# A change to a kernel

A Trainium2 kernel in raw Bass. Each change is traced through the code before it is run; then its result is given, and at the end why.

## The inputs

From the reference program:

~~~python
kernel_name = 'mk_xattn_ffn_d1_seqx_r8_43a415'
~~~

The reference program's inputs, by name, type and shape:

~~~text
x: float32 [128, 64, 128]
ctx_1024: float32 [128, 64, 128]
L0_xattn_Wq: float32 [128, 128]
L0_xattn_bq: float32 [128]
L0_xattn_Wk: float32 [128, 128]
L0_xattn_bk: float32 [128]
L0_xattn_Wv: float32 [128, 128]
L0_xattn_bv: float32 [128]
L0_xattn_Wo: float32 [128, 128]
L0_xattn_bo: float32 [128]
L0_ffn_Wr: float32 [8, 128]
L0_ffn_br: float32 [8]
L0_ffn_W1: float32 [8, 512, 128]
L0_ffn_b1: float32 [8, 512]
L0_ffn_W2: float32 [8, 128, 512]
L0_ffn_b2: float32 [8, 128]
~~~

## The kernel

This version passes the check below. Parts that the changes do not touch are left out, as marked.

~~~python
import concourse.bass as bass
from concourse import mybir
from contextlib import ExitStack
import numpy as np
P = 128
D = 128
SEQ = 64
BATCH = 128
TOK = BATCH * SEQ
NT = TOK // P
GT = 4
NG = NT // GT
GW = GT * P
H = 16
DK = D // H
HP = H // 2
E = 8
F = 512
FC = F // P
CAP = TOK + P
NB = TOK // P + E
PADS = NB - TOK // P
ROWS = E * CAP + PADS * P
KR = 4
ST = 4 * GT
NS = NT // ST
RR = 8
RW = 2 * D + 4
ID = 2 * D
EPS = 1e-5
SCALE = float(1.0 / np.sqrt(np.float32(DK)))
C_ID, C_TRI, C_ONE, C_OB, C_JM, C_PREF, C_BASE, C_LIM, C_BLK, C_EPS, C_END = np.cumsum(
# ... lines 33 to 55 left out
    def __init__(self, it, r, ring):
        self.it, self.r, self.ring = it, r, ring
        self.n = it * ring + r
    def back(self, k):
        q, r = divmod(self.r - k, self.ring)
        return Step(self.it + q if q else self.it, r, self.ring)
def need(eng, sem, value):
    if not isinstance(value, int) or value > 0:
        eng.wait_ge(sem, value)
def steps(eng, first, last, ring, body, peel=0, tail=0):
    lo = -(-max(first, peel) // ring)
    hi = (last - tail) // ring
    for n in range(first, lo * ring):
        body(Step(n // ring, n % ring, ring))
    if hi - lo > 1:
        with eng.Fori(lo, hi) as it:
            for r in range(ring):
                body(Step(it, r, ring))
    else:
        hi = lo
    for n in range(hi * ring, last):
        body(Step(n // ring, n % ring, ring))
def build(nc, x, ctxT, wq, wk, wv, wo, bq, bk, bv, bo, wr, br, w1, b1, w2, b2, con, pad, ids, out):
    f32, i32 = mybir.dt.float32, mybir.dt.int32
    ALU, ACT, AX = mybir.AluOpType, mybir.ActivationFunctionType, mybir.AxisListType
    x_v = x.rearrange("(t p) d -> p t d", p=P)
    rows = nc.dram_tensor("rows", (ROWS, RW), f32).ap()
    ctx = ExitStack()
    with ctx:
        def sb(name, *shape, dt=f32):
            return ctx.enter_context(nc.sbuf_tensor(name, list(shape), dt))
        def sem(name):
            return ctx.enter_context(nc.semaphore(name))
        def sems(name, n):
            return [sem(f"{name}{i}") for i in range(n)]
        X = sb("X", P, NT, D)
        BIG = sb("BIG", P, 3 * TOK)
        QT = BIG[:, 0:TOK]
        KT = BIG[:, TOK:2 * TOK]
        V = BIG[:, 2 * TOK:3 * TOK]
        C = sb("C", P, C_END)
        ident, tri, ones = C[:, C_ID:C_ID + P], C[:, C_TRI:C_TRI + P], C[:, C_ONE:C_ONE + P]
        WQ, WK, WV, WO = (sb(n, P, D) for n in ("WQ", "WK", "WV", "WO"))
        BV, BO = sb("BV", P, D), sb("BO", P, D)
        BQK = sb("BQK", P, 2)
        WR, BR = sb("WR", P, E), sb("BR", P, E)
        STAT = sb("STAT", P, GT, 6)
        MS = sb("MS", P, 4, GT)
        MV = sb("MV", P, 2, 2, GT)
        SD = sb("SD", P, 2, GT)
        RSTD = sb("RSTD", P, GT)
        QS = sb("QS", P, KR, P)
        KJ = sb("KJ", P, KR, 2, 4, SEQ)
        KM = sb("KM", P, KR, 2, H, SEQ)
        SB = sb("SB", P, 2, H * SEQ)
        MX = sb("MX", P, 2, H)
        PT = sb("PT", P, 2, HP, P)
        XN = SB[:].rearrange("p r (t d) -> p (r t) d", d=D)[:, 0:2 * GT, :].rearrange("p (r t) d -> p r t d", r=2)
        XNT = SB[:, 1, :].rearrange("p (r w) -> p r w", r=2)
        CT = PT[:, 0].rearrange("p (r a) d -> p r (a d)", r=2)
        VP = sb("VP", P, 2, 2, HP, 32)
        RD = sb("RD", P, P)
        OT = sb("OT", P, 2, P)
        def big(at, *shape):
            n = int(np.prod(shape))
            v = BIG[:, at:at + n]
            if len(shape) == 2:
                v = v.rearrange("p (a b) -> p a b", a=shape[0])
            if len(shape) == 3:
                v = v.rearrange("p (a b c) -> p a b c", a=shape[0], b=shape[1])
            return v, at + n
        at = 0
        RG, at = big(at, NT, RW)
        X1T, at = big(at, ST * P)
        STAT2, at = big(at, ST, 6)
        MS2, at = big(at, 4, ST)
        MV2, at = big(at, 1, 2, ST)
        SD2, at = big(at, 1, ST)
        RSTD2, at = big(at, ST)
        LG, at = big(at, ST, E)
        TOP, at = big(at, ST)
        HOT, at = big(at, ST + 1, E)
        PREF, at = big(at, ST, E)
        BASE, at = big(at, E)
        POS, at = big(at, ST + 1, E)
        DEST, at = big(at, ST)
        PADR, at = big(at, RW)
        CMP, at = big(at, NB * E)
        TE, at = big(at, 6, E)
        TB, at = big(at, 4, NB)
        B1, at = big(at, E, FC)
        B2, at = big(at, E, D)
        RT, at = big(at, RR, RW)
        XT, at = big(at, 2, P)
        km = KM[:].rearrange("p r b h k -> p (r b h k)")
        W2 = km[:, E * F:2 * E * F].rearrange("p (e c d) -> p e c d", e=E, c=FC)
        HT = SB[:, 0, :].rearrange("p (r f) -> p r f", r=2)
        YO = SB[:, 1, :].rearrange("p (r d) -> p r d", r=RR)
        W1S = PT[:].rearrange("p r a b -> p (r a b)").rearrange("p (r f) -> p r f", r=4)
        assert at <= 3 * TOK
        IDS = sb("IDS", P, NT, dt=i32)
        DESTI = sb("DESTI", P, NS, ST, dt=i32)
        TABI = sb("TABI", 1, 2, NB, dt=i32)
        CNTI = sb("CNTI", 1, E, dt=i32)
        PS = ctx.enter_context(nc.psum_tensor("PS", [P, 8 * 512], f32))
        def bank(k, n=1):
            return PS[:, 512 * k:512 * (k + n)]
        con_in, con2_in, w2_in = sem("con_in"), sem("con2_in"), sem("w2_in")
        x_in, ct_in = sems("x_in", 2), sems("ct_in", 2)
        stat_done, mv_done, sd_done, rstd_done, xn_done = (sem(n) for n in ("stat_done", "mv_done", "sd_done", "rstd_done", "xn_done"))
# ... lines 166 to 174 left out
        wo_done, x1_done = sem("wo_done"), sem("x1_done")
        half_done, gap_done, half2, gap2 = (sem(n) for n in ("half_done", "gap_done", "half2", "gap2"))
        stat2, mv2, sd2, rstd2, xn2 = (sem(n) for n in ("stat2", "mv2", "sd2", "rstd2", "xn2"))
        x1c_done, id_done, xt2_done, x1t_ready = (sem(n) for n in ("x1c_done", "id_done", "xt2_done", "x1t_ready"))
        lg_done, lg_ready, top_done, eq_done, pref_done, best_done, hot_done = (
            sem(n) for n in ("lg_done", "lg_ready", "top_done", "eq_done", "pref_done", "best_done", "hot_done"))
        rank_done, base_first, pos_done, posm_done, dest_done, desti_done = (
# ... lines 182 to 184 left out
        padr_in, pads_out, pad_out = sem("padr_in"), sem("pads_out"), sem("pad_out")
        cnt_ready, tab_step, tab_ready = sem("cnt_ready"), sem("tab_step"), sem("tab_ready")
        rt_in, w1_in, y_out = sems("rt_in", RR), sems("w1_in", 4), sems("y_out", RR)
        w1_all = sem("w1_all")
        bx_done, bxt_ready, h_done, hb_done, h_ready = (sem(n) for n in ("bx_done", "bxt_ready", "h_done", "hb_done", "h_ready"))
        y_done, yx_done, yo_ready = sem("y_done"), sem("yx_done"), sem("yo_ready")
        block = ctx.enter_context(nc.Block())
        @block.sync
        def _(sp):
            for dst, src in ((C[:], con), (WQ[:], wq), (WK[:], wk), (WV[:], wv), (BQK[:, 0:1], bq),
                             (BQK[:, 1:2], bk), (WO[:], wo), (BV[:], bv), (BO[:], bo), (WR[:], wr),
                             (BR[:], br), (IDS[:], ids)):
                sp.dma_start(dst, src).then_inc(con_in, 16)
            def load_group(s):
                def go(before):
                    if before:
                        sp.wait_ge(stat_done, s.n - 1)
                    sp.dma_start(X[:, bass.ds(s.n * GT, GT), :], x_v[:, bass.ds(s.n * GT, GT), :]).then_inc(x_in[s.r], 16)
                    if before:
                        sp.wait_ge(v_done, s.n - 1)
                        sp.wait_ge(k_done, s.n - 1)
                    sp.dma_start(CT[:, s.r, :], ctxT[:, bass.ds(s.n * GW, GW)]).then_inc(ct_in[s.r], 16)
                go(not isinstance(s.n, int) or s.n >= 2)
            steps(sp, 0, NG, 2, load_group, peel=2)
            sp.wait_ge(q_kept, NG)
            sp.wait_ge(zeroed, 2)
            def spread(s):
                need(sp, s_done, s.n - KR + 1)
                sp.dma_start(QS[:, s.r, :], QT[:, bass.ds(s.n * P, P)]).then_inc(qs_in[s.r], 16)
                sp.wait_ge(kj_done, s.n + 1)
                for g in range(4):
                    r = slice(32 * g, 32 * g + 32)
                    sp.dma_start(KM[r, s.r, :, 4 * g:4 * g + 4, :], KJ[r, s.r]).then_inc(km_in[s.r], 16)
            steps(sp, 0, NT, KR, spread, peel=4)
            sp.wait_ge(s_done, NT)
            sp.dma_start(km[:, 0:E * F], w1).then_inc(w1_all, 16)
            sp.dma_start(W2, w2).then_inc(w2_in, 16)
            sp.wait_ge(vp_done, NT)
            for r in range(KR):
                sp.wait_ge(qs_in[r], 16 * (NT // KR))
            sp.dma_start(PADR[:], pad).then_inc(padr_in, 16)
            sp.dma_start(B1[:], b1).then_inc(w2_in, 16)
            sp.dma_start(B2[:], b2).then_inc(w2_in, 16)
            sp.wait_ge(padr_in, 16)
            for k in range(PADS):
                sp.dma_start(rows[E * CAP + k * P:E * CAP + (k + 1) * P, :], PADR[:]).then_inc(pads_out, 16)
            sp.wait_ge(cnt_ready, 1)
            for e in range(E // 2):
                end = sp.value_load(CNTI[0:1, e:e + 1], min_val=0, max_val=ROWS - P)
                sp.dma_start(rows[bass.ds(end, P), :], PADR[:]).then_inc(pads_out, 16)
            sp.wait_ge(tab_ready, 1)
            sp.wait_ge(w1_all, 16)
            sp.wait_ge(pads_out, 16 * (PADS + E))
            sp.wait_ge(routed, 16 * NT)
            def load_block(s):
                whole = not isinstance(s.n, int)
                if whole or s.n < NB:
                    row = sp.value_load(TABI[0:1, 0, bass.ds(s.n, 1)], min_val=0, max_val=ROWS - P)
                    need(sp, y_out[s.r], 16 * s.it)
                    sp.dma_start(RT[:, s.r, :], rows[bass.ds(row, P), :]).then_inc(rt_in[s.r], 16)
                if whole or s.n >= 3:
                    b = s.back(3)
                    ex = sp.value_load(TABI[0:1, 1, bass.ds(b.n, 1)], min_val=0, max_val=E - 1)
                    need(sp, h_done, b.n - 3)
                    sp.dma_start(W1S[:, b.r % 4, :], km[:, bass.ds(ex * F, F)]).then_inc(w1_in[b.r % 4], 16)
            steps(sp, 0, NB + 3, RR, load_block, peel=RR, tail=3)
        @block.gpsimd
        def _(pool):
            nc.gpsimd.memset(KM[:], 0.0).then_inc(zeroed, 1)
            nc.gpsimd.memset(VP[:], 0.0).then_inc(zeroed, 1)
            pool.wait_ge(bo_ready, 1)
            def add_bias(s):
                pool.wait_ge(xn_done, s.n + 1)
                g = X[:, bass.ds(s.n * GT, GT), :]
                nc.gpsimd.tensor_tensor(g, g, BO[:].unsqueeze(1).to_broadcast([P, GT, D]), ALU.add).then_inc(xb_done, 1)
            steps(pool, 0, NG, 2, add_bias)
            jmask = C[:, C_JM:C_JM + 4 * SEQ].rearrange("p (j k) -> p j k", j=4)
            pool.wait_ge(k_kept, NG)
            pool.wait_ge(v_kept, NG)
            pool.wait_ge(zeroed, 2)
            def masks(s):
                whole = not isinstance(s.n, int)
                if whole or s.n < NT:
                    need(pool, km_in[s.r], 64 * s.it)
                    for b in range(2):
                        k = KT[:, bass.ds(s.n * P + SEQ * b, SEQ)].unsqueeze(1).to_broadcast([P, 4, SEQ])
                        last = nc.gpsimd.tensor_tensor(KJ[:, s.r, b], k, jmask, ALU.mult)
                    last.then_inc(kj_done, 1)
                if whole or s.n >= 3:
                    t = s.back(3)
                    need(pool, od_done, t.n - 1)
                    for z in range(2):
                        dst = VP[:, t.r % 2].rearrange("p b (c z) m -> p (b c) z m", z=2)[:, :, z, 16 * z:16 * z + 16].rearrange("p g (r w) -> p g r w", w=DK)
                        v = V[:, bass.ds(t.n * P, P)].rearrange("p (g z w) -> p g z w", z=2, w=DK)[:, :, z, :].unsqueeze(2).to_broadcast([P, 8, 2, DK])
                        own = C[:, C_OB:C_OB + 16].rearrange("p (r w) -> p r w", w=DK).unsqueeze(1).to_broadcast([P, 8, 2, DK])
                        last = nc.gpsimd.tensor_tensor(dst, v, own, ALU.mult)
                    last.then_inc(vp_done, 1)
            steps(pool, 0, NT + 3, KR, masks, peel=8, tail=3)
            last_row, last_token = pool.to_reg(ROWS - 1), pool.to_reg(TOK - 1)
            pool.wait_ge(x1_done, NT)
            for r in range(KR):
                pool.wait_ge(qs_in[r], 16 * (NT // KR))
            nc.gpsimd.tensor_copy(RG[:, :, ID:ID + 1].bitcast(i32), IDS[:].unsqueeze(2)).then_inc(id_done, 1)
            pool.wait_ge(id_done, 1)
            def route(s):
                pool.wait_ge(dest_done, s.n + 1)
                nc.gpsimd.tensor_copy(DESTI[:, s.r, :], DEST[:]).then_inc(desti_done, 1)
                pool.wait_ge(desti_done, s.n + 1)
                pool.wait_ge(x1c_done, s.n + 1)
                pool.sem_inc(sent, 1)
                for t in range(ST):
                    at = s.n * ST + t
                    nc.gpsimd.indirect_dma_start(
                        out=rows, out_offset=bass.IndirectOffsetOnAxis(ap=DESTI[:, s.r, t:t + 1], axis=0),
                        in_=RG[:, bass.ds(at, 1), :].rearrange("p a w -> p (a w)"), in_offset=None,
                        bounds_check=last_row, oob_is_err=False).then_inc(routed, 16)
            steps(pool, 0, NS, NS, route)
            def home(s):
                pool.wait_ge(yo_ready, s.n + 1)
                pool.sem_inc(sent, 1)
                nc.gpsimd.indirect_dma_start(
                    out=out, out_offset=bass.IndirectOffsetOnAxis(ap=RT[:, s.r, ID:ID + 1].bitcast(i32), axis=0),
                    in_=YO[:, s.r, :], in_offset=None, bounds_check=last_token, oob_is_err=False).then_inc(y_out[s.r], 16)
            steps(pool, 0, NB, RR, home)
            for r in range(RR):
                pool.wait_ge(y_out[r], 16 * (NB // RR))
        @block.scalar
        def _(act):
            act.wait_ge(con_in, 16 * 12)
            def root(s, dst, src, mv, sd, rstd):
                need(act, rstd, s.n + 1 - s.ring)
                act.wait_ge(mv, s.n + 1)
                nc.scalar.activation(dst[:, s.r, :], src[:, s.r, 1, :], ACT.Sqrt, bias=C[:, C_EPS:C_EPS + 1]).then_inc(sd, 1)
            def keep(t):
                whole = not isinstance(t.n, int)
                if whole or t.n < NG:
                    root(t, SD, MV, mv_done, sd_done, rstd_done)
                if not whole and t.n < 1:
                    return
                s = t.back(1)
                act.wait_ge(xt_done, s.n + 1)
                need(act, q_done, s.n - 1)
                nc.scalar.copy(XNT[:, s.r, :], bank(s.r)).then_inc(xnt_ready, 1)
                act.wait_ge(k_done, s.n + 1)
                nc.scalar.activation(KT[:, bass.ds(s.n * GW, GW)], bank(4 + s.r), ACT.Identity, bias=BQK[:, 1:2]).then_inc(k_kept, 1)
                act.wait_ge(q_done, s.n + 1)
                nc.scalar.activation(QT[:, bass.ds(s.n * GW, GW)], bank(2 + s.r), ACT.Identity, bias=BQK[:, 0:1]).then_inc(q_kept, 1)
            steps(act, 0, NG + 1, 2, keep, peel=4, tail=1)
            def softmax(s):
                if isinstance(s.n, int) and s.n >= NT:
                    pass
                else:
                    act.wait_ge(sub_done, s.n + 1)
                    nc.scalar.activation(SB[:, s.r, :], SB[:, s.r, :], ACT.Exp, scale=SCALE).then_inc(exp_done, 1)
                if isinstance(s.n, int) and s.n < 1:
                    return
                b = s.back(1)
                act.wait_ge(pt_done, b.n + 1)
                need(act, od_done, b.n - 1)
                nc.scalar.copy(PT[:, b.r].rearrange("p a b -> p (a b)"), bank(4, 2)).then_inc(pt_ready, 1)
            steps(act, 0, NT + 1, 2, softmax, peel=4, tail=1)
            act.wait_ge(x1_done, NT)
            for r in range(KR):
                act.wait_ge(qs_in[r], 16 * (NT // KR))
            def stage3(s):
                root(s, SD2, MV2, mv2, sd2, rstd2)
                nc.scalar.copy(RG[:, bass.ds(s.n * ST, ST), D:2 * D], X[:, bass.ds(s.n * ST, ST), :]).then_inc(x1c_done, 1)
                need(act, lg_done, s.n)
                for j in range(4):
                    act.wait_ge(xt2_done, s.n * 4 + j + 1)
                    nc.scalar.copy(X1T[:, j * GW:(j + 1) * GW], bank(j)).then_inc(x1t_ready, 1)
            steps(act, 0, NS, 1, stage3, peel=1)
            def ffn(s):
                if not (isinstance(s.n, int) and s.n >= NB):
                    act.wait_ge(bx_done, s.n + 1)
                    need(act, h_done, s.n - 1)
                    nc.scalar.copy(XT[:, s.r % 2, :], bank(s.r % 2)[:, 0:P]).then_inc(bxt_ready, 1)
                if isinstance(s.n, int) and s.n < 1:
                    return
                b = s.back(1)
                act.wait_ge(hb_done, b.n + 1)
                nc.scalar.activation(HT[:, b.r % 2, :], HT[:, b.r % 2, :], ACT.Relu).then_inc(h_ready, 1)
            act.wait_ge(padr_in, 16)
            act.wait_ge(cnt_ready, 1)
            for e in range(E // 2, E):
                end = act.value_load(CNTI[0:1, e:e + 1], min_val=0, max_val=ROWS - P)
                act.dma_start(rows[bass.ds(end, P), :], PADR[:]).then_inc(pads_out, 16)
            act.wait_ge(lg_done, NS)
            steps(act, 0, NB + 1, 4, ffn, peel=4, tail=1)
        @block.vector
        def _(dve):
            dve.wait_ge(con_in, 16 * 12)
            dve.wait_ge(bo_mm, 1)
            nc.vector.tensor_tensor(BO[:], bank(0)[:, 0:D], BO[:], ALU.add).then_inc(bo_ready, 1)
            def moments(src, s, tiles, bufs, stat, half, gap, mv, done):
                n = s.n
                st, ms, mvs, _ = bufs
                need(dve, half, n)
                need(dve, mv, n)
                for t in range(tiles):
                    last = nc.vector.bn_stats(st[:, t, :], src(t))
                last.then_inc(stat, 1)
                dve.wait_ge(stat, n + 1)
                m0, m1, v0, v1 = (st[:, :, k] for k in (1, 4, 2, 5))
                nc.vector.tensor_tensor(ms[:, 0, :], m0, m1, ALU.add)
                nc.vector.tensor_tensor(ms[:, 1, :], v0, v1, ALU.add)
                nc.vector.tensor_tensor(ms[:, 2, :], m0, m1, ALU.subtract).then_inc(half, 1)
                dve.wait_ge(half, n + 1)
                need(dve, done, n + 1 - s.ring)
                nc.vector.tensor_scalar(mvs[:, s.r, 0, :], ms[:, 0, :], 0.5, None, ALU.mult)
                nc.vector.scalar_tensor_tensor(ms[:, 3, :], ms[:, 2, :], 0.25, ms[:, 2, :], ALU.mult, ALU.mult).then_inc(gap, 1)
                dve.wait_ge(gap, n + 1)
                nc.vector.scalar_tensor_tensor(mvs[:, s.r, 1, :], ms[:, 1, :], 1.0 / D, ms[:, 3, :], ALU.mult, ALU.add).then_inc(mv, 1)
            def normalise(src, dst, s, tiles, bufs, root, sd, rstd, done):
                n = s.n
                _, _, mvs, inv = bufs
                need(dve, done, n)
                dve.wait_ge(sd, n + 1)
                nc.vector.reciprocal(inv[:], root[:, s.r, :]).then_inc(rstd, 1)
                dve.wait_ge(rstd, n + 1)
                for t in range(tiles):
                    last = nc.vector.tensor_scalar(dst(t), src(t), mvs[:, s.r, 0, t:t + 1], inv[:, t:t + 1], ALU.subtract, ALU.mult)
                last.then_inc(done, 1)
            def stage1(s):
                whole = not isinstance(s.n, int)
                if whole or s.n < NG:
                    dve.wait_ge(x_in[s.r], 16 * (s.it + 1))
                    xg = X[:, bass.ds(s.n * GT, GT), :]
                    moments(lambda t: xg[:, t, :], s, GT, (STAT, MS, MV, RSTD), stat_done, half_done, gap_done, mv_done, xn_done)
                if whole or 1 <= s.n < NG + 1:
                    b = s.back(1)
                    need(dve, xt_done, b.n - 1)
                    xb = X[:, bass.ds(b.n * GT, GT), :]
                    normalise(lambda t: xb[:, t, :], lambda t: XN[:, b.r, t, :], b, GT, (STAT, MS, MV, RSTD), SD, sd_done, rstd_done, xn_done)
                if not whole and s.n < 2:
                    return
                b = s.back(2)
                dve.wait_ge(v_done, b.n + 1)
                nc.vector.tensor_copy(V[:, bass.ds(b.n * GW, GW)], bank(6 + b.r)).then_inc(v_kept, 1)
            steps(dve, 0, NG + 2, 2, stage1, peel=4, tail=2)
            def stage2(s):
                whole = not isinstance(s.n, int)
                if whole or s.n < NT:
# ... lines 428 to 433 left out
                    nc.vector.tensor_tensor(SB[:, s.r].rearrange("p (h k) -> p h k", h=H), sc,
                                            MX[:, s.r, :].unsqueeze(2).to_broadcast([P, H, SEQ]), ALU.subtract).then_inc(sub_done, 1)
                if whole or s.n >= 3:
                    b = s.back(3)
                    dve.wait_ge(wo_done, b.n + 1)
                    xt = X[:, bass.ds(b.n, 1), :].rearrange("p a d -> p (a d)")
                    nc.vector.tensor_tensor(xt, bank(6 + b.r)[:, 256:384], xt, ALU.add).then_inc(x1_done, 1)
                if whole or 2 <= s.n < NT + 2:
                    b = s.back(2)
                    need(dve, ot_ready, b.n)
                    dve.wait_ge(od_done, b.n + 1)
                    nc.vector.reciprocal(RD[:], bank(6 + b.r)[:, 128:256]).then_inc(rd_done, 1)
                    dve.wait_ge(rd_done, b.n + 1)
                    need(dve, wo_done, b.n - 1)
                    nc.vector.tensor_tensor(OT[:, b.r, :], bank(6 + b.r)[:, 0:128], RD[:], ALU.mult).then_inc(ot_ready, 1)
            dve.wait_ge(xb_done, NG)
            steps(dve, 0, NT + 3, 2, stage2, peel=4, tail=3)
# ... lines 451 to 455 left out
            nc.vector.tensor_copy(BASE[:], C[:, C_BASE:C_BASE + E]).then_inc(base_carry, 1)
            def stage3(s):
                whole = not isinstance(s.n, int)
                bufs = (STAT2, MS2, MV2, RSTD2)
                if whole or s.n < NS:
                    xg = X[:, bass.ds(s.n * ST, ST), :]
                    moments(lambda t: xg[:, t, :], s, ST, bufs, stat2, half2, gap2, mv2, xn2)
                b = s.back(1)
                if whole or s.n >= 1:
                    need(dve, dest_done, b.n)
                    need(dve, desti_done, b.n)
                    dve.wait_ge(lg_done, b.n + 1)
                    nc.vector.tensor_tensor(LG[:], bank(5)[:, 0:ST * E].rearrange("p (t e) -> p t e", e=E),
                                            BR[:].unsqueeze(1).to_broadcast([P, ST, E]), ALU.add).then_inc(lg_ready, 1)
                    dve.wait_ge(lg_ready, b.n + 1)
                    nc.vector.tensor_reduce(TOP[:], LG[:], axis=AX.X, op=ALU.max).then_inc(top_done, 1)
                    dve.wait_ge(top_done, b.n + 1)
                    nc.vector.tensor_tensor(PREF[:], LG[:], TOP[:].unsqueeze(2).to_broadcast([P, ST, E]), ALU.is_ge).then_inc(eq_done, 1)
                    dve.wait_ge(eq_done, b.n + 1)
                    nc.vector.tensor_tensor(LG[:], PREF[:], C[:, C_PREF:C_PREF + E].unsqueeze(1).to_broadcast([P, ST, E]), ALU.mult).then_inc(pref_done, 1)
                    dve.wait_ge(pref_done, b.n + 1)
                    nc.vector.tensor_reduce(TOP[:], LG[:], axis=AX.X, op=ALU.max).then_inc(best_done, 1)
                    dve.wait_ge(best_done, b.n + 1)
                    need(dve, rank_done, b.n)
                    nc.vector.tensor_tensor(HOT[:, 0:ST, :], LG[:], TOP[:].unsqueeze(2).to_broadcast([P, ST, E]), ALU.is_ge).then_inc(hot_done, 1)
                if whole or s.n < NS:
                    xg = X[:, bass.ds(s.n * ST, ST), :]
                    rg = RG[:, bass.ds(s.n * ST, ST), :]
                    normalise(lambda t: xg[:, t, :], lambda t: rg[:, t, 0:D], s, ST, bufs, SD2, sd2, rstd2, xn2)
                if whole or s.n >= 1:
                    dve.wait_ge(rank_done, b.n + 1)
                    dve.wait_ge(base_carry, b.n + 1)
                    dve.wait_ge(hot_done, b.n + 1)
                    nc.vector.tensor_tensor(POS[:], bank(4)[:, 0:(ST + 1) * E].rearrange("p (t e) -> p t e", e=E),
                                            BASE[:].unsqueeze(1).to_broadcast([P, ST + 1, E]), ALU.add).then_inc(pos_done, 1)
                    dve.wait_ge(pos_done, b.n + 1)
                    nc.vector.tensor_copy(BASE[:], POS[:, ST, :]).then_inc(base_carry, 1)
                    nc.vector.tensor_tensor(LG[:], POS[:, 0:ST, :], HOT[:, 0:ST, :], ALU.mult).then_inc(posm_done, 1)
                    dve.wait_ge(posm_done, b.n + 1)
                    nc.vector.tensor_reduce(DEST[:], LG[:], axis=AX.X, op=ALU.add).then_inc(dest_done, 1)
# ... lines 496 to 499 left out
            def link(ins):
                made[0] += 1
                ins.then_inc(tab_step, 1)
                dve.wait_ge(tab_step, made[0])
            def row(k):
                return TE[0:1, k, :]
# ... lines 506 to 525 left out
            link(nc.vector.tensor_scalar(TB[0:1, 2, :], TB[0:1, 0, :], float(E - 1), None, ALU.min))
            nc.vector.tensor_copy(TABI[:, 1, :], TB[0:1, 2, :]).then_inc(tab_ready, 1)
            dve.wait_ge(w2_in, 48)
            dve.wait_ge(tab_ready, 1)
            def ffn(s):
                whole = not isinstance(s.n, int)
                if whole or s.n < NB:
                    ex = dve.value_load(TABI[0:1, 1, bass.ds(s.n, 1)], min_val=0, max_val=E - 1)
                    dve.wait_ge(h_done, s.n + 1)
                    need(dve, y_done, s.n - 1)
                    nc.vector.tensor_tensor(HT[:, s.r % 2, :].rearrange("p (c t) -> p c t", c=FC),
                                            bank(2 + s.r % 2).rearrange("p (c t) -> p c t", c=FC),
                                            B1[:, bass.ds(ex, 1), :].rearrange("p a c -> p (a c)").unsqueeze(2).to_broadcast([P, FC, P]),
                                            ALU.add).then_inc(hb_done, 1)
                if whole or s.n >= 1:
                    b = s.back(1)
                    exb = dve.value_load(TABI[0:1, 1, bass.ds(b.n, 1)], min_val=0, max_val=E - 1)
                    need(dve, y_out[b.r], 16 * b.it)
                    dve.wait_ge(y_done, b.n + 1)
                    nc.vector.tensor_tensor(YO[:, b.r, :], bank(4 + b.r % 2)[:, 0:D],
                                            B2[:, bass.ds(exb, 1), :].rearrange("p a c -> p (a c)"), ALU.add).then_inc(yx_done, 1)
                    dve.wait_ge(yx_done, b.n + 1)
                    nc.vector.tensor_tensor(YO[:, b.r, :], YO[:, b.r, :], RT[:, b.r, D:2 * D], ALU.add).then_inc(yo_ready, 1)
            steps(dve, 0, NB + 1, RR, ffn, peel=RR, tail=1)
        @block.tensor
        def _(pe):
            pe.wait_ge(con_in, 16 * 12)
            nc.tensor.matmul(bank(0)[:, 0:D], BV[:], WO[:], start=True, stop=True).then_inc(bo_mm, 1)
            pe.wait_ge(bo_ready, 1)
            def stage1(s):
                whole = not isinstance(s.n, int)
                pe.wait_ge(xn_done, s.n + 1)
                need(pe, xnt_ready, s.n - 1)
                for t in range(GT):
                    last = nc.tensor.transpose(bank(s.r)[:, t * P:(t + 1) * P], XN[:, s.r, t, :], ident)
                last.then_inc(xt_done, 1)
                pe.wait_ge(ct_in[s.r], 16 * (s.it + 1))
                need(pe, k_kept, s.n - 1)
                nc.tensor.matmul(bank(4 + s.r), WK[:], CT[:, s.r, :], start=True, stop=True).then_inc(k_done, 1)
                need(pe, v_kept, s.n - 1)
                for b in range(2 * GT):
                    for r in range(2):
                        h = slice(SEQ * r, SEQ * r + SEQ)
                        last = nc.tensor.matmul(bank(6 + s.r)[h, b * SEQ:(b + 1) * SEQ], CT[:, s.r, b * SEQ:(b + 1) * SEQ],
                                                WV[:, h], start=True, stop=True)
                last.then_inc(v_done, 1)
                pe.wait_ge(xnt_ready, s.n + 1)
                need(pe, q_kept, s.n - 1)
                nc.tensor.matmul(bank(2 + s.r), WQ[:], XNT[:, s.r, :], start=True, stop=True).then_inc(q_done, 1)
# ... lines 575 to 622 left out
            def stage3(s):
                whole = not isinstance(s.n, int)
                if whole or s.n >= 1:
                    b = s.back(1)
                    pe.wait_ge(hot_done, b.n + 1)
                    need(pe, pos_done, b.n)
                    sums = bank(4)[:, 0:(ST + 1) * E]
                    nc.tensor.matmul(sums, tri, HOT[:].rearrange("p t e -> p (t e)"), start=True, stop=False)
                    for t in range(ST):
                        last = nc.tensor.matmul(sums[:, (t + 1) * E:].rearrange("p (t e) -> p t e", e=E), ones,
                                                HOT[:, t:t + 1, :].to_broadcast([P, ST - t, E]), start=False, stop=t == ST - 1)
                    last.then_inc(rank_done, 1)
                if whole or s.n < NS:
                    pe.wait_ge(xn2, s.n + 1)
                    for j in range(4):
                        need(pe, x1t_ready, s.n * 4 - 3 + j)
                        for t in range(GT):
                            last = nc.tensor.transpose(bank(j)[:, t * P:(t + 1) * P], RG[:, s.n * ST + j * GT + t, 0:D], ident)
                        last.then_inc(xt2_done, 1)
                    need(pe, lg_ready, s.n)
                    for t in range(ST):
                        if t % GT == 0:
                            pe.wait_ge(x1t_ready, s.n * 4 + t // GT + 1)
                        last = nc.tensor.matmul(bank(5)[:, t * E:(t + 1) * E], X1T[:, t * P:(t + 1) * P], WR[:], start=True, stop=True)
                    last.then_inc(lg_done, 1)
            steps(pe, 0, NS + 1, NS, stage3)
            pe.wait_ge(w2_in, 48)
            pe.wait_ge(tab_ready, 1)
            def transpose_rows(s):
                whole = not isinstance(s.n, int)
                pe.wait_ge(rt_in[s.r], 16 * (s.it + 1))
                need(pe, bxt_ready, s.n - 1)
                nc.tensor.transpose(bank(s.r % 2)[:, 0:P], RT[:, s.r, 0:D], ident).then_inc(bx_done, 1)
            def ffn(s):
                whole = not isinstance(s.n, int)
                if whole or s.n < NB:
                    transpose_rows(s)
                if whole or 1 <= s.n < NB + 1:
                    b = s.back(1)
                    pe.wait_ge(bxt_ready, b.n + 1)
                    pe.wait_ge(w1_in[b.r % 4], 16 * (2 * b.it + b.r // 4 + 1))
                    need(pe, hb_done, b.n - 1)
                    for c in range(FC):
                        last = nc.tensor.matmul(bank(2 + b.r % 2)[:, c * P:(c + 1) * P], W1S[:, b.r % 4, c * P:(c + 1) * P],
                                                XT[:, b.r % 2, :], start=True, stop=True)
                    last.then_inc(h_done, 1)
                if whole or s.n >= 2:
                    b = s.back(2)
                    ex = pe.value_load(TABI[0:1, 1, bass.ds(b.n, 1)], min_val=0, max_val=E - 1)
                    pe.wait_ge(h_ready, b.n + 1)
                    need(pe, yx_done, b.n - 1)
                    for c in range(FC):
                        w = W2[:, bass.ds(ex, 1), c, :].rearrange("p a d -> p (a d)")
                        last = nc.tensor.matmul(bank(4 + b.r % 2)[:, 0:D], HT[:, b.r % 2, c * P:(c + 1) * P], w,
                                                start=c == 0, stop=c == FC - 1)
                    last.then_inc(y_done, 1)
            steps(pe, 0, NB + 2, RR, ffn, peel=RR, tail=2)
def kernel(x, ctx_1024, L0_xattn_Wq, L0_xattn_bq, L0_xattn_Wk, L0_xattn_bk, L0_xattn_Wv, L0_xattn_bv,
# ... lines 681 to 683 left out
    def lay(a):
        return np.ascontiguousarray(a)
# ... lines 686 to 703 left out
    args = [nc.dram_tensor("in_" + k, a.shape, mybir.dt.from_np(a.dtype), kind="ExternalInput").ap()
            for k, a in arrays.items()]
    out = nc.dram_tensor("out", (TOK, D), mybir.dt.float32, kind="ExternalOutput").ap()
# ... lines 707 to 710 left out
~~~

## The check

Each version is built for the chip and then run in the instruction-level simulator with its race detector on. The run must end, and the outputs must be finite and agree with the reference within bounds. A version can fail by a data race, a semaphore race, a deadlock, NaN or inf, wrong values, a read of memory that it has not written, or a refusal by the build. The simulator fills memory that was never written with NaN and refuses most reads of bytes that still belong to an earlier tile. The race detector takes semaphore waits and drains, with what follows from them, as order. Queue order serves between TensorE's matmuls and transposes, except in the row-tile case below; on another engine it does not order a compute instruction's write after an earlier compute instruction's read, whatever the distance. It also counts as data races, when nothing orders them, two engines on one PSUM bank and 32-partition quadrant, reads included; two matmuls from different row tiles of one tiling mode into one bank and quadrant; and two Pool instructions in which different Q7 cores both read or both write the same 16 partitions, the cores being counted from each operand's start partition. A wait on an engine's compute instruction covers its earlier compute instructions. Most reads of SBUF or PSUM bytes last written under another tensor's name are refused, padding included.

## Change 1, to the kernel above

~~~diff
--- before.py
+++ after.py
@@ -25,8 +25,8 @@
 ST = 4 * GT
 NS = NT // ST
 RR = 8
-RW = 2 * D + 4
-ID = 2 * D
+ID, MU, RS = D, D + 1, D + 2
+RW = D + 4
 EPS = 1e-5
 SCALE = float(1.0 / np.sqrt(np.float32(DK)))
 C_ID, C_TRI, C_ONE, C_OB, C_JM, C_PREF, C_BASE, C_LIM, C_BLK, C_EPS, C_END = np.cumsum(
@@ -88,7 +88,7 @@
             return ctx.enter_context(nc.semaphore(name))
         def sems(name, n):
             return [sem(f"{name}{i}") for i in range(n)]
-        X = sb("X", P, NT, D)
+        X = sb("X", P, NT, RW)
         BIG = sb("BIG", P, 3 * TOK)
         QT = BIG[:, 0:TOK]
         KT = BIG[:, TOK:2 * TOK]
@@ -125,13 +125,12 @@
                 v = v.rearrange("p (a b c) -> p a b c", a=shape[0], b=shape[1])
             return v, at + n
         at = 0
-        RG, at = big(at, NT, RW)
+        X1N, at = big(at, ST, D)
         X1T, at = big(at, ST * P)
         STAT2, at = big(at, ST, 6)
         MS2, at = big(at, 4, ST)
-        MV2, at = big(at, 1, 2, ST)
-        SD2, at = big(at, 1, ST)
-        RSTD2, at = big(at, ST)
+        VAR2, at = big(at, ST)
+        SD2, at = big(at, ST)
         LG, at = big(at, ST, E)
         TOP, at = big(at, ST)
         HOT, at = big(at, ST + 1, E)
@@ -146,6 +145,7 @@
         B1, at = big(at, E, FC)
         B2, at = big(at, E, D)
         RT, at = big(at, RR, RW)
+        RN, at = big(at, 4, P)
         XT, at = big(at, 2, P)
         km = KM[:].rearrange("p r b h k -> p (r b h k)")
         W2 = km[:, E * F:2 * E * F].rearrange("p (e c d) -> p e c d", e=E, c=FC)
@@ -175,7 +175,7 @@
         wo_done, x1_done = sem("wo_done"), sem("x1_done")
         half_done, gap_done, half2, gap2 = (sem(n) for n in ("half_done", "gap_done", "half2", "gap2"))
         stat2, mv2, sd2, rstd2, xn2 = (sem(n) for n in ("stat2", "mv2", "sd2", "rstd2", "xn2"))
-        x1c_done, id_done, xt2_done, x1t_ready = (sem(n) for n in ("x1c_done", "id_done", "xt2_done", "x1t_ready"))
+        id_done, xt2_done, x1t_ready = (sem(n) for n in ("id_done", "xt2_done", "x1t_ready"))
         lg_done, lg_ready, top_done, eq_done, pref_done, best_done, hot_done = (
             sem(n) for n in ("lg_done", "lg_ready", "top_done", "eq_done", "pref_done", "best_done", "hot_done"))
         rank_done, base_first, pos_done, posm_done, dest_done, desti_done = (
@@ -185,7 +185,7 @@
         padr_in, pads_out, pad_out = sem("padr_in"), sem("pads_out"), sem("pad_out")
         cnt_ready, tab_step, tab_ready = sem("cnt_ready"), sem("tab_step"), sem("tab_ready")
         rt_in, w1_in, y_out = sems("rt_in", RR), sems("w1_in", 4), sems("y_out", RR)
-        w1_all = sem("w1_all")
+        w1_all, rn_done = sem("w1_all"), sem("rn_done")
         bx_done, bxt_ready, h_done, hb_done, h_ready = (sem(n) for n in ("bx_done", "bxt_ready", "h_done", "hb_done", "h_ready"))
         y_done, yx_done, yo_ready = sem("y_done"), sem("yx_done"), sem("yo_ready")
         block = ctx.enter_context(nc.Block())
@@ -199,7 +199,7 @@
                 def go(before):
                     if before:
                         sp.wait_ge(stat_done, s.n - 1)
-                    sp.dma_start(X[:, bass.ds(s.n * GT, GT), :], x_v[:, bass.ds(s.n * GT, GT), :]).then_inc(x_in[s.r], 16)
+                    sp.dma_start(X[:, bass.ds(s.n * GT, GT), 0:D], x_v[:, bass.ds(s.n * GT, GT), :]).then_inc(x_in[s.r], 16)
                     if before:
                         sp.wait_ge(v_done, s.n - 1)
                         sp.wait_ge(k_done, s.n - 1)
@@ -233,7 +233,6 @@
                 end = sp.value_load(CNTI[0:1, e:e + 1], min_val=0, max_val=ROWS - P)
                 sp.dma_start(rows[bass.ds(end, P), :], PADR[:]).then_inc(pads_out, 16)
             sp.wait_ge(tab_ready, 1)
-            sp.wait_ge(w1_all, 16)
             sp.wait_ge(pads_out, 16 * (PADS + E))
             sp.wait_ge(routed, 16 * NT)
             def load_block(s):
@@ -242,12 +241,7 @@
                     row = sp.value_load(TABI[0:1, 0, bass.ds(s.n, 1)], min_val=0, max_val=ROWS - P)
                     need(sp, y_out[s.r], 16 * s.it)
                     sp.dma_start(RT[:, s.r, :], rows[bass.ds(row, P), :]).then_inc(rt_in[s.r], 16)
-                if whole or s.n >= 3:
-                    b = s.back(3)
-                    ex = sp.value_load(TABI[0:1, 1, bass.ds(b.n, 1)], min_val=0, max_val=E - 1)
-                    need(sp, h_done, b.n - 3)
-                    sp.dma_start(W1S[:, b.r % 4, :], km[:, bass.ds(ex * F, F)]).then_inc(w1_in[b.r % 4], 16)
-            steps(sp, 0, NB + 3, RR, load_block, peel=RR, tail=3)
+            steps(sp, 0, NB, RR, load_block, peel=RR)
         @block.gpsimd
         def _(pool):
             nc.gpsimd.memset(KM[:], 0.0).then_inc(zeroed, 1)
@@ -255,7 +249,7 @@
             pool.wait_ge(bo_ready, 1)
             def add_bias(s):
                 pool.wait_ge(xn_done, s.n + 1)
-                g = X[:, bass.ds(s.n * GT, GT), :]
+                g = X[:, bass.ds(s.n * GT, GT), 0:D]
                 nc.gpsimd.tensor_tensor(g, g, BO[:].unsqueeze(1).to_broadcast([P, GT, D]), ALU.add).then_inc(xb_done, 1)
             steps(pool, 0, NG, 2, add_bias)
             jmask = C[:, C_JM:C_JM + 4 * SEQ].rearrange("p (j k) -> p j k", j=4)
@@ -284,19 +278,17 @@
             pool.wait_ge(x1_done, NT)
             for r in range(KR):
                 pool.wait_ge(qs_in[r], 16 * (NT // KR))
-            nc.gpsimd.tensor_copy(RG[:, :, ID:ID + 1].bitcast(i32), IDS[:].unsqueeze(2)).then_inc(id_done, 1)
+            nc.gpsimd.tensor_copy(X[:, :, ID:ID + 1].bitcast(i32), IDS[:].unsqueeze(2)).then_inc(id_done, 1)
             pool.wait_ge(id_done, 1)
             def route(s):
                 pool.wait_ge(dest_done, s.n + 1)
                 nc.gpsimd.tensor_copy(DESTI[:, s.r, :], DEST[:]).then_inc(desti_done, 1)
                 pool.wait_ge(desti_done, s.n + 1)
-                pool.wait_ge(x1c_done, s.n + 1)
                 pool.sem_inc(sent, 1)
                 for t in range(ST):
-                    at = s.n * ST + t
                     nc.gpsimd.indirect_dma_start(
                         out=rows, out_offset=bass.IndirectOffsetOnAxis(ap=DESTI[:, s.r, t:t + 1], axis=0),
-                        in_=RG[:, bass.ds(at, 1), :].rearrange("p a w -> p (a w)"), in_offset=None,
+                        in_=X[:, s.n * ST + t, :], in_offset=None,
                         bounds_check=last_row, oob_is_err=False).then_inc(routed, 16)
             steps(pool, 0, NS, NS, route)
             def home(s):
@@ -314,11 +306,11 @@
             def root(s, dst, src, mv, sd, rstd):
                 need(act, rstd, s.n + 1 - s.ring)
                 act.wait_ge(mv, s.n + 1)
-                nc.scalar.activation(dst[:, s.r, :], src[:, s.r, 1, :], ACT.Sqrt, bias=C[:, C_EPS:C_EPS + 1]).then_inc(sd, 1)
+                nc.scalar.activation(dst, src, ACT.Sqrt, bias=C[:, C_EPS:C_EPS + 1]).then_inc(sd, 1)
             def keep(t):
                 whole = not isinstance(t.n, int)
                 if whole or t.n < NG:
-                    root(t, SD, MV, mv_done, sd_done, rstd_done)
+                    root(t, SD[:, t.r, :], MV[:, t.r, 1, :], mv_done, sd_done, rstd_done)
                 if not whole and t.n < 1:
                     return
                 s = t.back(1)
@@ -347,30 +339,30 @@
             for r in range(KR):
                 act.wait_ge(qs_in[r], 16 * (NT // KR))
             def stage3(s):
-                root(s, SD2, MV2, mv2, sd2, rstd2)
-                nc.scalar.copy(RG[:, bass.ds(s.n * ST, ST), D:2 * D], X[:, bass.ds(s.n * ST, ST), :]).then_inc(x1c_done, 1)
+                root(s, SD2[:], VAR2[:], mv2, sd2, rstd2)
                 need(act, lg_done, s.n)
                 for j in range(4):
                     act.wait_ge(xt2_done, s.n * 4 + j + 1)
                     nc.scalar.copy(X1T[:, j * GW:(j + 1) * GW], bank(j)).then_inc(x1t_ready, 1)
             steps(act, 0, NS, 1, stage3, peel=1)
+            act.wait_ge(w1_all, 16)
+            act.wait_ge(tab_ready, 1)
             def ffn(s):
-                if not (isinstance(s.n, int) and s.n >= NB):
-                    act.wait_ge(bx_done, s.n + 1)
-                    need(act, h_done, s.n - 1)
-                    nc.scalar.copy(XT[:, s.r % 2, :], bank(s.r % 2)[:, 0:P]).then_inc(bxt_ready, 1)
-                if isinstance(s.n, int) and s.n < 1:
-                    return
-                b = s.back(1)
-                act.wait_ge(hb_done, b.n + 1)
-                nc.scalar.activation(HT[:, b.r % 2, :], HT[:, b.r % 2, :], ACT.Relu).then_inc(h_ready, 1)
-            act.wait_ge(padr_in, 16)
-            act.wait_ge(cnt_ready, 1)
-            for e in range(E // 2, E):
-                end = act.value_load(CNTI[0:1, e:e + 1], min_val=0, max_val=ROWS - P)
-                act.dma_start(rows[bass.ds(end, P), :], PADR[:]).then_inc(pads_out, 16)
-            act.wait_ge(lg_done, NS)
-            steps(act, 0, NB + 1, 4, ffn, peel=4, tail=1)
+                whole = not isinstance(s.n, int)
+                if whole or s.n < NB:
+                    ex = act.value_load(TABI[0:1, 1, bass.ds(s.n, 1)], min_val=0, max_val=E - 1)
+                    need(act, h_done, s.n - 3)
+                    act.dma_start(W1S[:, s.r % 4, :], km[:, bass.ds(ex * F, F)]).then_inc(w1_in[s.r % 4], 16)
+                if whole or 1 <= s.n < NB + 1:
+                    b = s.back(1)
+                    act.wait_ge(bx_done, b.n + 1)
+                    need(act, h_done, b.n - 1)
+                    nc.scalar.copy(XT[:, b.r % 2, :], bank(b.r % 2)[:, 0:P]).then_inc(bxt_ready, 1)
+                if whole or s.n >= 2:
+                    b = s.back(2)
+                    act.wait_ge(hb_done, b.n + 1)
+                    nc.scalar.activation(HT[:, b.r % 2, :], HT[:, b.r % 2, :], ACT.Relu).then_inc(h_ready, 1)
+            steps(act, 0, NB + 2, RR, ffn, peel=RR, tail=2)
         @block.vector
         def _(dve):
             dve.wait_ge(con_in, 16 * 12)
@@ -378,7 +370,7 @@
             nc.vector.tensor_tensor(BO[:], bank(0)[:, 0:D], BO[:], ALU.add).then_inc(bo_ready, 1)
             def moments(src, s, tiles, bufs, stat, half, gap, mv, done):
                 n = s.n
-                st, ms, mvs, _ = bufs
+                st, ms, mean, var = bufs
                 need(dve, half, n)
                 need(dve, mv, n)
                 for t in range(tiles):
@@ -391,31 +383,30 @@
                 nc.vector.tensor_tensor(ms[:, 2, :], m0, m1, ALU.subtract).then_inc(half, 1)
                 dve.wait_ge(half, n + 1)
                 need(dve, done, n + 1 - s.ring)
-                nc.vector.tensor_scalar(mvs[:, s.r, 0, :], ms[:, 0, :], 0.5, None, ALU.mult)
+                nc.vector.tensor_scalar(mean, ms[:, 0, :], 0.5, None, ALU.mult)
                 nc.vector.scalar_tensor_tensor(ms[:, 3, :], ms[:, 2, :], 0.25, ms[:, 2, :], ALU.mult, ALU.mult).then_inc(gap, 1)
                 dve.wait_ge(gap, n + 1)
-                nc.vector.scalar_tensor_tensor(mvs[:, s.r, 1, :], ms[:, 1, :], 1.0 / D, ms[:, 3, :], ALU.mult, ALU.add).then_inc(mv, 1)
-            def normalise(src, dst, s, tiles, bufs, root, sd, rstd, done):
+                nc.vector.scalar_tensor_tensor(var, ms[:, 1, :], 1.0 / D, ms[:, 3, :], ALU.mult, ALU.add).then_inc(mv, 1)
+            def normalise(src, dst, s, tiles, mean, inv, root, sd, rstd, done):
                 n = s.n
-                _, _, mvs, inv = bufs
                 need(dve, done, n)
                 dve.wait_ge(sd, n + 1)
-                nc.vector.reciprocal(inv[:], root[:, s.r, :]).then_inc(rstd, 1)
+                nc.vector.reciprocal(inv, root).then_inc(rstd, 1)
                 dve.wait_ge(rstd, n + 1)
                 for t in range(tiles):
-                    last = nc.vector.tensor_scalar(dst(t), src(t), mvs[:, s.r, 0, t:t + 1], inv[:, t:t + 1], ALU.subtract, ALU.mult)
+                    last = nc.vector.tensor_scalar(dst(t), src(t), mean[:, t:t + 1], inv[:, t:t + 1], ALU.subtract, ALU.mult)
                 last.then_inc(done, 1)
             def stage1(s):
                 whole = not isinstance(s.n, int)
                 if whole or s.n < NG:
                     dve.wait_ge(x_in[s.r], 16 * (s.it + 1))
-                    xg = X[:, bass.ds(s.n * GT, GT), :]
-                    moments(lambda t: xg[:, t, :], s, GT, (STAT, MS, MV, RSTD), stat_done, half_done, gap_done, mv_done, xn_done)
+                    xg = X[:, bass.ds(s.n * GT, GT), 0:D]
+                    moments(lambda t: xg[:, t, :], s, GT, (STAT, MS, MV[:, s.r, 0, :], MV[:, s.r, 1, :]), stat_done, half_done, gap_done, mv_done, xn_done)
                 if whole or 1 <= s.n < NG + 1:
                     b = s.back(1)
                     need(dve, xt_done, b.n - 1)
-                    xb = X[:, bass.ds(b.n * GT, GT), :]
-                    normalise(lambda t: xb[:, t, :], lambda t: XN[:, b.r, t, :], b, GT, (STAT, MS, MV, RSTD), SD, sd_done, rstd_done, xn_done)
+                    xb = X[:, bass.ds(b.n * GT, GT), 0:D]
+                    normalise(lambda t: xb[:, t, :], lambda t: XN[:, b.r, t, :], b, GT, MV[:, b.r, 0, :], RSTD[:], SD[:, b.r, :], sd_done, rstd_done, xn_done)
                 if not whole and s.n < 2:
                     return
                 b = s.back(2)
@@ -436,7 +427,7 @@
                 if whole or s.n >= 3:
                     b = s.back(3)
                     dve.wait_ge(wo_done, b.n + 1)
-                    xt = X[:, bass.ds(b.n, 1), :].rearrange("p a d -> p (a d)")
+                    xt = X[:, bass.ds(b.n, 1), 0:D].rearrange("p a d -> p (a d)")
                     nc.vector.tensor_tensor(xt, bank(6 + b.r)[:, 256:384], xt, ALU.add).then_inc(x1_done, 1)
                 if whole or 2 <= s.n < NT + 2:
                     b = s.back(2)
@@ -456,10 +447,9 @@
             nc.vector.tensor_copy(BASE[:], C[:, C_BASE:C_BASE + E]).then_inc(base_carry, 1)
             def stage3(s):
                 whole = not isinstance(s.n, int)
-                bufs = (STAT2, MS2, MV2, RSTD2)
                 if whole or s.n < NS:
                     xg = X[:, bass.ds(s.n * ST, ST), :]
-                    moments(lambda t: xg[:, t, :], s, ST, bufs, stat2, half2, gap2, mv2, xn2)
+                    moments(lambda t: xg[:, t, 0:D], s, ST, (STAT2, MS2, xg[:, :, MU], VAR2[:]), stat2, half2, gap2, mv2, xn2)
                 b = s.back(1)
                 if whole or s.n >= 1:
                     need(dve, dest_done, b.n)
@@ -480,8 +470,8 @@
                     nc.vector.tensor_tensor(HOT[:, 0:ST, :], LG[:], TOP[:].unsqueeze(2).to_broadcast([P, ST, E]), ALU.is_ge).then_inc(hot_done, 1)
                 if whole or s.n < NS:
                     xg = X[:, bass.ds(s.n * ST, ST), :]
-                    rg = RG[:, bass.ds(s.n * ST, ST), :]
-                    normalise(lambda t: xg[:, t, :], lambda t: rg[:, t, 0:D], s, ST, bufs, SD2, sd2, rstd2, xn2)
+                    need(dve, xt2_done, 4 * s.n)
+                    normalise(lambda t: xg[:, t, 0:D], lambda t: X1N[:, t, :], s, ST, xg[:, :, MU], xg[:, :, RS], SD2[:], sd2, rstd2, xn2)
                 if whole or s.n >= 1:
                     dve.wait_ge(rank_done, b.n + 1)
                     dve.wait_ge(base_carry, b.n + 1)
@@ -530,23 +520,29 @@
             def ffn(s):
                 whole = not isinstance(s.n, int)
                 if whole or s.n < NB:
-                    ex = dve.value_load(TABI[0:1, 1, bass.ds(s.n, 1)], min_val=0, max_val=E - 1)
-                    dve.wait_ge(h_done, s.n + 1)
-                    need(dve, y_done, s.n - 1)
-                    nc.vector.tensor_tensor(HT[:, s.r % 2, :].rearrange("p (c t) -> p c t", c=FC),
-                                            bank(2 + s.r % 2).rearrange("p (c t) -> p c t", c=FC),
+                    need(dve, bx_done, s.n - 3)
+                    dve.wait_ge(rt_in[s.r], 16 * (s.it + 1))
+                    nc.vector.tensor_scalar(RN[:, s.r % 4, :], RT[:, s.r, 0:D], RT[:, s.r, MU:MU + 1], RT[:, s.r, RS:RS + 1],
+                                            ALU.subtract, ALU.mult).then_inc(rn_done, 1)
+                if whole or 2 <= s.n < NB + 2:
+                    b = s.back(2)
+                    ex = dve.value_load(TABI[0:1, 1, bass.ds(b.n, 1)], min_val=0, max_val=E - 1)
+                    dve.wait_ge(h_done, b.n + 1)
+                    need(dve, y_done, b.n - 1)
+                    nc.vector.tensor_tensor(HT[:, b.r % 2, :].rearrange("p (c t) -> p c t", c=FC),
+                                            bank(2 + b.r % 2).rearrange("p (c t) -> p c t", c=FC),
                                             B1[:, bass.ds(ex, 1), :].rearrange("p a c -> p (a c)").unsqueeze(2).to_broadcast([P, FC, P]),
                                             ALU.add).then_inc(hb_done, 1)
-                if whole or s.n >= 1:
-                    b = s.back(1)
+                if whole or s.n >= 3:
+                    b = s.back(3)
                     exb = dve.value_load(TABI[0:1, 1, bass.ds(b.n, 1)], min_val=0, max_val=E - 1)
                     need(dve, y_out[b.r], 16 * b.it)
                     dve.wait_ge(y_done, b.n + 1)
                     nc.vector.tensor_tensor(YO[:, b.r, :], bank(4 + b.r % 2)[:, 0:D],
                                             B2[:, bass.ds(exb, 1), :].rearrange("p a c -> p (a c)"), ALU.add).then_inc(yx_done, 1)
                     dve.wait_ge(yx_done, b.n + 1)
-                    nc.vector.tensor_tensor(YO[:, b.r, :], YO[:, b.r, :], RT[:, b.r, D:2 * D], ALU.add).then_inc(yo_ready, 1)
-            steps(dve, 0, NB + 1, RR, ffn, peel=RR, tail=1)
+                    nc.vector.tensor_tensor(YO[:, b.r, :], YO[:, b.r, :], RT[:, b.r, 0:D], ALU.add).then_inc(yo_ready, 1)
+            steps(dve, 0, NB + 3, RR, ffn, peel=RR, tail=3)
         @block.tensor
         def _(pe):
             pe.wait_ge(con_in, 16 * 12)
@@ -637,7 +633,7 @@
                     for j in range(4):
                         need(pe, x1t_ready, s.n * 4 - 3 + j)
                         for t in range(GT):
-                            last = nc.tensor.transpose(bank(j)[:, t * P:(t + 1) * P], RG[:, s.n * ST + j * GT + t, 0:D], ident)
+                            last = nc.tensor.transpose(bank(j)[:, t * P:(t + 1) * P], X1N[:, j * GT + t, :], ident)
                         last.then_inc(xt2_done, 1)
                     need(pe, lg_ready, s.n)
                     for t in range(ST):
@@ -650,9 +646,9 @@
             pe.wait_ge(tab_ready, 1)
             def transpose_rows(s):
                 whole = not isinstance(s.n, int)
-                pe.wait_ge(rt_in[s.r], 16 * (s.it + 1))
+                pe.wait_ge(rn_done, s.n + 1)
                 need(pe, bxt_ready, s.n - 1)
-                nc.tensor.transpose(bank(s.r % 2)[:, 0:P], RT[:, s.r, 0:D], ident).then_inc(bx_done, 1)
+                nc.tensor.transpose(bank(s.r % 2)[:, 0:P], RN[:, s.r % 4, :], ident).then_inc(bx_done, 1)
             def ffn(s):
                 whole = not isinstance(s.n, int)
                 if whole or s.n < NB:
~~~

### Trace

**Step 1. Hunks in order.**
- Constants: `RW` goes from 260 to 132 words; `ID, MU, RS` become columns 128, 129 and 130.
- `X` becomes [P, 64, 132].
- BIG carve: `RG`, `MV2` and `RSTD2` go; `X1N`, `VAR2` and `RN` come.
- Semaphores: `x1c_done` goes, `rn_done` comes.
- sp: the x load goes to columns 0:D. The wait on `w1_all` and the W1S load leave `load_block`, whose `steps` now ends at NB.
- pool: bias on 0:D, ids into `X[:, :, ID]`, and `route` sends X rows.
- act: `root` takes views, and `stage3` loses the residual copy. `ffn` gains the W1S load. The four-trip `pads_out` loop and the waits on `padr_in`, `cnt_ready` and `lg_done` are removed.
- dve: mean and 1/sd go into X columns, normalised rows into `X1N`. In `ffn` a normalise into `RN` is added, with bias and output one trip later.
- pe: transposes read `X1N` and `RN`.

**Step 2. Space.**
X grows by 64·4·4 = 1024 bytes per partition. The larger printed tensors are X 33792, BIG 98304, KM 32768, and KJ, SB and PT at 8192 each. The size of C is left out (constants), so no exact total can be formed, but the growth is small. Inside BIG the carve shrinks: X1N 2048 words replaces RG's 16640, and RN adds 512, so `assert at <= 3 * TOK` holds easily.

**Step 3. Stage 3 statistics, n = 0, 1, 3.**
Can `VAR2` be overwritten while act reads it? At n = 1 dve writes it after `normalise` of trip 0, which did `dve.wait_ge(sd, n + 1)` with sd2 ≥ 1, so act's read was finished. `SD2` is rewritten by act only after `need(act, rstd, s.n + 1 - s.ring)`, that is rstd2 ≥ 1 at n = 1. The mean column is written before `gap` and read after sd2. RS is written with `.then_inc(rstd, 1)` and read after `dve.wait_ge(rstd, n + 1)`. Each buffer has its wait.

**Step 4. X1N, a single buffer.**
`need(dve, xt2_done, 4 * s.n)` makes trip 1 wait for 4 and trip 3 for 12. PE makes four increments per group, after reading all of `X1N`. Could that lock? PE's transposes of group n-1 need xn2 ≥ n, already issued by dve in trip n-1, and x1t_ready from act, which needs lg_done of earlier groups only. No cycle arises.

**Step 5. Route.**
`in_=X[:, s.n * ST + t, :]` needs MU and RS of group n. `route` waits `dest_done, s.n + 1`. That increment comes in dve's trip n+1, after normalise n, and a wait on an engine's compute instruction covers its earlier compute instructions. `steps(pool, 0, NS, NS, route)` has hi - lo = 1 and unrolls, so the index is an integer. IDs are waited by `id_done`, and columns 0:D by `x1_done`.
Columns sent are 0 to 131. Writers: 0:D x load, bias and residual; 128 pool; 129 and 130 dve. Who writes column 131? No printed line does, and untouched left-out lines were written for an X only 128 wide. The DMA therefore moves four never-written bytes per token into `rows` and later into `RT[:, r, 131]`. No compute reads that column: dve takes 0:D, MU and RS, and `home` takes ID. RG's spare columns lay in BIG, which QT, KT and V had written, so this exposure is new. It is a possible G, or E, if a copy of fill bytes is refused.

**Step 6. W1S moved to act.**
Trip 0 loads block 0 into slot 0. Trip 4 refills slot 0 after h_done ≥ 1, so block 0's matmuls are done. Trip 1 copies block 0's transpose, and trip 2 applies its Relu. PE waits `16 * (2 * b.it + b.r // 4 + 1)`: block 0 waits 16, block 4 waits 32, block 8 waits 48, which matches two loads per slot per ring trip. `act.wait_ge(w1_all, 16)` and `tab_ready` come first. Act's trip 4 needs h 0, which needs bxt 0 from act's trip 1: earlier in the queue, no cycle.

**Step 7. RN.**
Slot s % 4 at trip 4 waits bx_done ≥ 1, so the transpose of block 0 has read slot 0. PE waits `rn_done, s.n + 1`. The two pointer scalars, MU and RS, are SBUF columns of one dtype, legal on VectorE. dve bias at trip 2 takes block 0 and output at trip 3 takes block 0; `steps` ends at NB + 3 with tail 3, so the last block 71 is output at trip 74.

**Step 8. The pad counter, after the removed act loop.**
Waiter, in sp: `sp.wait_ge(pads_out, 16 * (PADS + E))`. NB = 72, PADS = 72 - 64 = 8, E = 8, so the value is 256.
Increments remaining:
- `for k in range(PADS)` gives 8 × 16 = 128.
- `for e in range(E // 2)` in sp, which the diff leaves as is, gives 4 × 16 = 64.
- act's `for e in range(E // 2, E)` gave 4 × 16 = 64 and is deleted.

Before the change 128 + 64 + 64 = 256 met the wait exactly. Now the printed total is 192. Do other lines supply 64? No added line touches `pads_out`. The exact count in the passing code leaves no role for an unseen increment in the left-out parts of stage2, the vector lines or the PE lines. The Trainium skill page on DMA says that a DMA raises its semaphore to its increment on completion, here 16 each, so twelve DMAs cannot reach 256.

**Step 9. What the stall does.**
sp never reaches `load_block`, so `rt_in` stays 0. dve's `ffn` trip 0 stops at `dve.wait_ge(rt_in[s.r], 16 * (s.it + 1))`. PE stops at `rn_done` ≥ 1, act at `bx_done` ≥ 1 in trip 1, and pool's `home` at `yo_ready` ≥ 1. No engine left can raise `pads_out`. The pad rows of experts 4 to 7 also go unwritten, but no block is read to show it.

**Step 10. Weighing.**
Two findings stand. The shortfall 192 against 256 holds on every schedule and stops the run. The unwritten column 131 is moved earlier, by `route`, but only as copied bytes that no engine computes with, so it fails only if the copy itself is refused. The stronger forecast is a hang at sp's `pads_out` wait, with a refused read of column 131 as the alternative.

Verdict before the run: it deadlocks (chance of passing: 2 in 100).

### Result

The version read memory that it had not written, or went out of bounds.

~~~text
RuntimeError: Attempt to read data for sbuf tensor X (id: 6) accessed memory that's partially uninitialized
~~~

## Trying a fix

Step 5 found this fault: the message's tensor X is the `in_` of `route`, whose 132 words include unwritten column 131. A repair must write that column before `id_done`. Step 8's hidden shortfall, 192 against 256 on `pads_out`, needs its four missing DMAs too.

~~~diff
--- before.py
+++ after.py
@@ -230,5 +230,5 @@
                 sp.dma_start(rows[E * CAP + k * P:E * CAP + (k + 1) * P, :], PADR[:]).then_inc(pads_out, 16)
             sp.wait_ge(cnt_ready, 1)
-            for e in range(E // 2):
+            for e in range(E):
                 end = sp.value_load(CNTI[0:1, e:e + 1], min_val=0, max_val=ROWS - P)
                 sp.dma_start(rows[bass.ds(end, P), :], PADR[:]).then_inc(pads_out, 16)
@@ -279,4 +279,5 @@
             for r in range(KR):
                 pool.wait_ge(qs_in[r], 16 * (NT // KR))
+            nc.gpsimd.memset(X[:, :, RS + 1:RW], 0.0)
             nc.gpsimd.tensor_copy(X[:, :, ID:ID + 1].bitcast(i32), IDS[:].unsqueeze(2)).then_inc(id_done, 1)
             pool.wait_ge(id_done, 1)
~~~

The memset covers column 131 of all 64 tiles, and the existing wait on `id_done` covers it before any scatter. With `range(E)`, SP issues 8 + 8 pad DMAs, 256 in all, and also writes the pad rows of experts 4 to 7. No space is added. The remaining risk is a race in the new `ffn` pipeline or the moved BIG regions, which likely rest on waits in left-out vector lines. Chance of passing: 82 in 100.

The patched version passed the check.

The run confirms the two hunks together and neither alone; it was not a run on a chip. Every column sent is now written, and SP supplies all 256 counts, so the patch cures the stall, while the memset changes no result. The pads give up their second issuing queue; act could issue four again. "must write that column" is too strong: rows of `D + 3` words would drop it, if left-out `pad` code allows.

## Why change 1 failed

The rule is the check's: most reads of memory that the version has not written fail, and a DMA's source counts as read. Before the change, `RG` lay in `BIG`, whose words `QT`, `KT` and `V` had written under the same name. On a chip this fault alone would carry four stray bytes per token, which printed compute never reads; the memset satisfies the check rather than mending a result.

The trace in hindsight. Step 10 went wrong. Step 5 had found the cause, and then step 10 ranked it below the stall, saying it "fails only if the copy itself is refused". That condition needed no doubt: the check lists such a read as a failure.

Step 10 rightly put the copy before the stall, and that order should have settled the forecast. `route` has no wait on `pads_out`, and dve reaches `dest_done` without sp's later waits, so the stall of sp does not hold `route` back.

Step 8's sum agrees with the printed lines. The hang itself was not run, but by the semaphore count it would stop a chip too.

Step 1 has a slip that does not touch the verdict: it puts dve's bias and output "one trip later", but bias moves from trip n to trip n+2 (`s.back(2)`) and output from `s.back(1)` to `s.back(3)`, so both move two trips, as step 7 uses them. It also says that the wait on `w1_all` leaves `load_block`, but that wait stood before the function, not in it.

To carry over. When an instruction or a DMA reads whole rows of a tensor that was widened or moved, list a writer for every column read, padding included, or read only the written columns. When a stall is also found, check whether the unwritten read is issued before it, since the read is then met first.
